# Transformer layer with gated recurrent attention, an MLP and routed experts

A Trainium2 kernel in raw Bass, and a series of changes to it. Each change is traced through the code, then its result is given.

The kernel writes one instruction stream per engine and orders them by hand with semaphores. A front stage normalises and projects 64 units of x (8 time blocks of 8 batch pairs), running 16 units ahead, and stores the results to `qkv_d` and `gat_d`; gpsimd, vector and scalar then run the recurrence step by step on `S` and store each block to `o_d`. Interleaved with the recurrence, `PHASES` schedules routing, the experts' gathers and scatters, and the back stage (`back_attn`, `back_mlp`, `back_sum`) that writes `out`. The eight PSUM banks are named and reused across phases, for example YB and LG for the outputs of the back stage. Loop bodies are traced once, so counters kept in Python, such as `count[0]` behind `link` and `relink`, have to return to the same value on every pass.

## The inputs

The reference program's inputs, by name, type and shape:

~~~text
L0_attn_x: float32 [16, 512, 256]
L0_attn_Wq: float32 [256, 256]
L0_attn_Wk: float32 [256, 256]
L0_attn_Wv: float32 [256, 256]
L0_attn_Wb: float32 [256, 16]
L0_attn_Wg: float32 [256, 16]
L0_attn_Wo: float32 [256, 256]
L0_attn_bo: float32 [256]
L0_attn_ln1_g: float32 [256]
L0_attn_ln1_b: float32 [256]
L0_attn_ln2_g: float32 [256]
L0_attn_ln2_b: float32 [256]
L0_attn_w1: float32 [256, 1024]
L0_attn_b1: float32 [1024]
L0_attn_w2: float32 [1024, 256]
L0_attn_b2: float32 [256]
L0_ffn_router_w: float32 [64, 256]
L0_ffn_w_gate: float32 [64, 256, 192]
L0_ffn_w_up: float32 [64, 256, 192]
L0_ffn_w_down: float32 [64, 192, 256]
L0_ffn_ws_gate_up: float32 [256, 384]
L0_ffn_ws_down: float32 [192, 256]
~~~

## The kernel

This version passes the check below. Parts that the changes do not touch are left out, as marked.

~~~python
from contextlib import ExitStack
import concourse.bass as bass
from concourse import mybir
ALU = mybir.AluOpType
ACT = mybir.ActivationFunctionType
AX = mybir.AxisListType
F32 = mybir.dt.float32
BF16 = mybir.dt.bfloat16
I32 = mybir.dt.int32
P = 128
B, T, D = 16, 512, 256
H, DH = 16, 16
DC = D // P
BLK = 64
NBLK = T // BLK
ST = 8
NB2 = B // 2
NT = NBLK * NB2
E, K, CAP = 64, 8, 128
F = 192
FH = F // 2
M = 4 * D
MC = M // P
TOK = B * T
XW = D + E
EPS = 1e-5
AHEAD = 2
RT = 4
S2 = DH * DH
ROUTE, EXPERTS, BACK2, BACK2_LATE, BACK1 = range(5)
PHASES = [(ROUTE, 0, 2), (EXPERTS, 2, 2), (BACK2, 4, 2), (BACK2_LATE, 6, 1), (BACK1, 7, 1)]
FST = 2 * 16
WLD = 10 * 16
BUF = 2
def layer(nc, x, Wq, Wk, Wv, Wb, Wg, Wo, bo, ln1_g, ln1_b, ln2_g, ln2_b, w1, b1, w2, b2,
          router_wT, w_gate, w_up, w_down, ws_gate_up, ws_down, out):
    ctx = ExitStack()
    with ctx:
        def sb(name, shape, dt=F32):
            return ctx.enter_context(nc.sbuf_tensor(name, shape, dt))
        def sem(name):
            return ctx.enter_context(nc.semaphore(name))
        qkv_d = nc.dram_tensor("qkv_d", (NBLK, B, 6, P, BLK), F32, kind="Internal").ap()
        gat_d = nc.dram_tensor("gat_d", (NBLK, B, 2, H, BLK), F32, kind="Internal").ap()
        o_d = nc.dram_tensor("o_d", (NBLK, B, 2, P, BLK), F32, kind="Internal").ap()
        xw_d = nc.dram_tensor("xw_d", (TOK + P, XW), F32, kind="Internal").ap()
        acc_d = nc.dram_tensor("acc_d", (TOK + P, D), F32, kind="Internal").ap()
        cum_d = nc.dram_tensor("cum_d", (E, BLK + TOK), F32, kind="Internal").ap()
# ... lines 49 to 90 left out
        S = [sb(f"S{h}", [P, ST, 2, S2]) for h in range(BUF)]
# ... lines 92 to 95 left out
        HS = ST // 2
# ... lines 97 to 104 left out
        REG = 12288
# ... lines 106 to 131 left out
        CW = BLK + 1
# ... lines 133 to 158 left out
        bank = [ctx.enter_context(nc.psum_tensor(f"bank{i}", [P, 512], F32)) for i in range(8)]
        FT, FQ, FV, TB, LG, G0, G1, YB = bank
        FRONT = (FT, FQ, FV)
# ... lines 162 to 164 left out
        xs_more = [sem(f"xs_more{i}") for i in range(BUF)]
        xs_used = sem("xs_used"); stats_in = sem("stats_in"); stats_done = sem("stats_done")
        pch = sem("pch"); vch = sem("vch"); ach = sem("ach")
        bias_mm = sem("bias_mm"); w_scaled = sem("w_scaled"); bias_done = sem("bias_done")
# ... lines 169 to 192 left out
        hT_done = sem("hT_done"); hT_ready = sem("hT_ready"); mid_done = sem("mid_done")
        gelu_done = sem("gelu_done"); out_done = sem("out_done"); fin_ready = sem("fin_ready")
        fin_st = [sem(f"fin_st{i}") for i in range(2)]
        passed = sem("passed")
        x_t = x.rearrange("(q b) (k t) d -> k q b t d", b=2, t=BLK)
        out_t = out.rearrange("(q b) (k t) d -> k q b t d", b=2, t=BLK)
# ... lines 199 to 210 left out
        def iteration(kb0, kb, jj, h):
            return (kb + kb0) * NB2 + jj * 2 + h
        def lookup(L):
            return (L >> 3) & 1, (L & 7) * ST
        UNITS_R = NT
        block = ctx.enter_context(nc.Block())
        def load_xs(queue, k, s, ld):
            for b in range(2):
                queue.dma_start(xs[s][BLK * b:BLK * (b + 1), :, :],
                                x_t[k].rearrange("q b t d -> b t q d")[b]).then_inc(ld[s], 16)
        @block.sync
        def _(sp):
# ... lines 223 to 231 left out
            def front_load(f, k, q, i):
                sp.dma_start(xt[i], x_t[k, q]).then_inc(xt_ld[i], 16)
            for i in range(2):
                front_load(i, 0, i, i)
            sp.dma_start(wo_s[:, :, :], Wo.rearrange("(c p) n -> p c n", p=P)).then_inc(const_ld, 16)
            sp.dma_start(rw_s[:, :, :], router_wT.rearrange("(c p) n -> p c n", p=P)).then_inc(const_ld, 16)
            sp.dma_start(wsgu_s[:, :, :], ws_gate_up.rearrange("(c p) n -> p c n", p=P)).then_inc(const_ld, 16)
            sp.dma_start(wsd_s[:, :, :], ws_down.rearrange("(c p) n -> p c n", p=FH)).then_inc(const_ld, 16)
            sp.dma_start(bo_s[:, :], bo.rearrange("(a n) -> a n", a=1)).then_inc(const_ld, 16)
            sp.dma_start(b2_s[:, :], b2.rearrange("(a n) -> a n", a=1)).then_inc(const_ld, 16)
            sp.dma_start(b1_in[:, :], b1.rearrange("(c p) -> p c", p=P), allow_slow_non_contiguous=True).then_inc(const_ld, 16)
            sp.wait_ge(consts, 5)
            sp.dma_start(xw_d[TOK:TOK + P, :], zeros[:, :]).then_inc(zero_st, 16)
            sp.dma_start(acc_d[TOK:TOK + P, :], zeros[:, 0:D]).then_inc(zero_st, 16)
            def front_store(f, k, q, i):
                sp.wait_ge(stg_ready, f + 1)
                sp.dma_start(qkv_st[k, q], stg[i].rearrange("p b i t -> p (b i) t")).then_inc(f_stored[i], 16)
                sp.dma_start(gat_st[k, q], gst[i].rearrange("p (b t) -> p b t", b=2)).then_inc(f_stored[i], 16)
            def load_window(k, par, jobs):
                for i in range(BUF):
                    sp.wait_ge(f_stored[i], jobs * (FST // 2))
                sp.sem_inc(passed, 1)
                for m in range(3):
                    for s in range(2):
                        sp.dma_start(win[m][:, par, s].rearrange("p d t -> p (d t)"), qkv_ld[k, m, s]).then_inc(win_ld, 16)
                for s in range(2):
                    for w in range(2):
                        sp.dma_start(gwin[:, par, s, w], gat_ld[k, s, w]).then_inc(win_ld, 16)
            def front_next(f, h):
                sp.wait_ge(xa_ready, f + 1)
                g_ = (f + 2) % NT
                front_load(f + 2, g_ // NB2, g_ % NB2, h)
            front_next(0, 0)
            with sp.Fori(0, AHEAD * NB2 // 2 - 1) as i:
                for h in range(2):
                    f = i * 2 + h
                    front_next(f + 1, 1 - h)
                    front_store(f, f // NB2, f % NB2, h)
            f = AHEAD * NB2 - 1
            front_next(f, 1)
            front_store(f - 1, AHEAD - 1, NB2 - 2, 0)
            front_store(f, AHEAD - 1, NB2 - 1, 1)
            load_window(0, 0, NB2)
            def route_load(I, k, q, h):
                for b in range(2):
                    sp.dma_start(x4[h][BLK * b:BLK * (b + 1), :, :], x_r[k, q, b]).then_inc(x4_ld[h], 16)
            def route_store(I, k, q, h):
                sp.wait_ge(w_ready, I + 1)
                sp.sem_inc(passed, 1)
                sp.wait_ge(acc_ready, (I + 1) * RT)
                for b in range(2):
                    sp.dma_start(xw_r[k, q, b], xw[h][BLK * b:BLK * (b + 1), :, :]).then_inc(r_stored[h], 16)
                    sp.dma_start(acc_r[k, q, b], acc4[h][BLK * b:BLK * (b + 1), :, :]).then_inc(r_stored[h], 16)
            def experts(n):
                for r in range(RT):
                    e = n * RT + r
                    sp.wait_ge(y_done, e + (UNITS_R - RT + 1))
                    sp.dma_start(ew_g[r], w_gate[e].rearrange("(c p) f -> p c f", p=P)).then_inc(ew_ld[r], 16)
                    sp.dma_start(ew_u[r], w_up[e].rearrange("(c p) f -> p c f", p=P)).then_inc(ew_ld[r], 16)
                    sp.dma_start(ew_d[r], w_down[e].rearrange("(c p) f -> p c f", p=FH)).then_inc(ew_ld[r], 16)
            def back_load(h, r, k, q):
                for g in range(2):
                    sp.dma_start(oT[h][r][:, g], o_ld[k, q, g]).then_inc(bk_ld[h][r], 16)
                sp.dma_start(xn_b[h][r], xw_t[k, q, :, :, 0:D]).then_inc(bk_ld[h][r], 16)
                sp.dma_start(ac_b[h][r], acc_t[k, q]).then_inc(bk_ld[h][r], 16)
            def back_store(c, r, k, q):
                sp.wait_ge(fin_ready, c + 1)
                sp.dma_start(out_t[k, q], fin[r]).then_inc(fin_st[r], 16)
            for phase, kb0, nb in PHASES:
                if phase == EXPERTS:
                    sp.wait_ge(cum_ready, 1)
                    sp.dma_start(cum_d[:, BLK:BLK + TOK], cum).then_inc(cum_st, 16)
                    sp.dma_start(cum_d[:, 0:BLK], zeros[0:E, 0:BLK]).then_inc(cum_st, 16)
                    sp.wait_ge(cum_st, 32)
                    cum_b = cum_d.rearrange("e (k j) -> k e j", j=BLK)
                    sp.dma_start(cur, cum_b[1:P + 1]).then_inc(cur_ld, 16)
                    sp.dma_start(prv, cum_b[0:P]).then_inc(cur_ld, 16)
                    sp.wait_ge(slots_ready, 1)
                if phase == ROUTE:
                    sp.wait_ge(stats_in, 2)
                    route_load(0, 0, 0, 0)
                if phase == BACK2:
                    sp.wait_ge(sc_done, 16 * E)
                    for r in range(RT):
                        sp.wait_ge(g_ld[0][r], 16 * (E // RT // 2 + 1))
                    sp.wait_ge(o_stored, 16)
                    sp.dma_start(w1_s, w1.rearrange("(c p) n -> p c n", p=P)).then_inc(mlp_ld, 16)
                    sp.dma_start(w2_s, w2.rearrange("(c p) n -> p c n", p=P)).then_inc(mlp_ld, 16)
                    for r in range(2):
                        back_load(0, r, 0, r)
                if phase == BACK1:
                    sp.wait_ge(o_stored, 7 * 16)
                    sp.wait_ge(fin_ready, 6 * NB2)
                    for r in range(2):
                        sp.wait_ge(bk_ld[0][r], 64 * 13)
                    back_load(0, 0, 6, 0)
                with sp.Fori(0, nb) as kb:
                    if phase != BACK1:
                        sp.wait_ge(act_staged, (kb + kb0) * NB2)
                        sp.wait_ge(pool_staged, (kb + kb0) * NB2)
                        sp.wait_ge(win_ld, (kb + (kb0 + 1)) * WLD)
                        load_window(kb + (kb0 + 1), (kb + (kb0 + 1)) & 1, (kb + (kb0 + 2)) * NB2)
                    with sp.Fori(0, NB2 // 2) as jj:
                        for h in range(2):
                            I = iteration(kb0, kb, jj, h)
                            j = jj * 2 + h
                            f = I + AHEAD * NB2
                            if phase in (ROUTE, EXPERTS, BACK2):
                                front_next(f, h)
                            if phase == ROUTE:
                                sp.wait_ge(acc_ready, I * RT)
                                n_ = (I + 1) % (2 * NB2)
                                route_load(I + 1, n_ // NB2, n_ % NB2, 1 - h)
                                front_store(f, f // NB2, f % NB2, h)
                                route_store(I, kb, j, h)
                            if phase == EXPERTS:
                                experts(kb * NB2 + j)
                                front_store(f, f // NB2, f % NB2, h)
                            if phase in (BACK2, BACK2_LATE):
                                n = (kb + (kb0 - 4)) * NB2 + j
                                n_ = (n + 1) % (3 * NB2)
                                sp.wait_ge(o_stored, (n_ // 4 + 1) * 16)
                                sp.sem_inc(passed, 1)
                                sp.wait_ge(fin_ready, n * 2)
                                for r in range(2):
                                    back_load(1 - h, r, n_ // 4, (n_ % 4) * 2 + r)
                                if phase == BACK2:
                                    front_store(f, f // NB2, f % NB2, h)
                                for r in range(2):
                                    back_store(n * 2 + r, r, n // 4, (n % 4) * 2 + r)
                            if phase == BACK1:
                                sp.wait_ge(fin_ready, j + 6 * NB2)
                                back_load(0, 1 - h, 6, (j + 1) % NB2)
                                back_store(j + 6 * NB2, h, 6, j)
            sp.wait_ge(o_stored, 16 * NBLK)
            for i in range(NB2 // 2 + 1):
                if i < NB2 // 2:
                    sp.wait_ge(fin_ready, 7 * NB2 + max(i - 1, 0) * 2)
                    if i == 1:
                        sp.wait_ge(bk_ld[0][0], 64 * (12 + 1 + 5))
                    for r in range(2):
                        back_load((i + 1) % 2, r, 7, i * 2 + r)
                if i:
                    for r in range(2):
                        back_store((i - 1) * 2 + r + 7 * NB2, r, 7, (i - 1) * 2 + r)
            for r in range(2):
                sp.wait_ge(fin_st[r], 16 * NT // 2)
                sp.wait_ge(r_stored[r], 64 * NB2)
            sp.wait_ge(zero_st, 32)
            for i in range(BUF):
                sp.wait_ge(f_stored[i], FST // 2 * NT)
                sp.wait_ge(xt_ld[i], 16 * (NT // 2 + 1))
        @block.gpsimd
        def _(pool):
            count = [0]
            def link(ins):
                count[0] += 1
                ins.then_inc(pch, 1)
                pool.wait_ge(pch, count[0])
            def relink():
                pool.wait_ge(pch, count[0])
                pool.sem_clear(pch)
                count[0] = 0
# ... lines 395 to 404 left out
            g.affine_select(out=ident[:, :], in_=ident[:, :], compare_op=ALU.not_equal, fill=1.0,
                            base=0, pattern=[[-1, P]], channel_multiplier=1).then_inc(consts, 1)
            pool.sem_inc(prod_done, 2)
            def power(o, a, which, n):
                return g.tensor_tensor(o, a, half_pow[:, which:which + 1].to_broadcast([P, n]), ALU.pow)
            def factors(part, lo, hi):
                n = hi - lo
                pool.wait_ge(stats_in, part + 1)
                link(g.tensor_scalar(tmp_st[:, lo:hi], var[:, lo:hi], EPS, None, ALU.add))
                link(power(rstd[:, lo:hi], tmp_st[:, lo:hi], 0, n))
# ... lines 415 to 422 left out
            def more_xs(i):
                for s in range(2):
                    pool.wait_ge(xs_used, i * 2 + (s - 1))
                    load_xs(pool, i * 2 + s, s, xs_more)
            more_xs(1)
            factors(0, 0, AHEAD * NB2)
            with pool.Fori(2, NBLK // 2) as i:
                more_xs(i)
            factors(1, AHEAD * NB2, NT)
            relink()
            def stage_values(L, h):
                par, t0 = lookup(L)
# ... lines 435 to 444 left out
            def stage_norm(L):
                pool.wait_ge(n2_ready, L + 1)
                power(nrm[:, :], n2[:, :], 1, ST * 2).then_inc(nrm_ready, 1)
# ... lines 448 to 472 left out
                link(g.tensor_tensor(r1[:, :, :], rp[:, :, 0:8], rp[:, :, 8:16], ALU.add))
                link(g.tensor_tensor(r2[:, :, :], r1[:, :, 0:4], r1[:, :, 4:8], ALU.add))
                link(g.tensor_tensor(r3[:, :, :], r2[:, :, 0:2], r2[:, :, 2:4], ALU.add))
                a = r3[:, :, :].rearrange("p (t s v) c -> p s v t c", t=HS, s=2)
                for s in range(2):
                    link(g.tensor_tensor(oblk[:, s, :, bass.ds(j * ST + lo, HS)], a[:, s, :, :, 0], a[:, s, :, :, 1], ALU.add))
            def gather(n, before, h):
                if before is not None:
                    pool.wait_ge(sc_done, before * 16)
                    pool.wait_ge(yw_ready, before)
                link(g.tensor_copy(idx4[h], idx_i[:, bass.ds(n * RT, RT)]))
                for r in range(RT):
                    g.indirect_dma_start(xg[h][r], None, xw_d[:, :],
                                         bass.IndirectOffsetOnAxis(ap=idx4[h][:, r:r + 1], axis=0)).then_inc(g_ld[h][r], 16)
            def scatter(e, r, h):
                pool.wait_ge(yw_ready, e + 1)
                pool.wait_ge(sc_done, e * 16)
                pool.sem_inc(passed, 1)
                g.indirect_dma_start(acc_d[:, :], bass.IndirectOffsetOnAxis(ap=idx4[h][:, r:r + 1], axis=0),
                                     yw[h][r], None, compute_op=ALU.add).then_inc(sc_done, 16)
            stage_values(0, 0)
            stage_norm(0)
            stage_keys(0, 0)
            stage_norm(1)
            for phase, kb0, nb in PHASES:
                if phase == EXPERTS:
                    pool.wait_ge(slots_ready, 1)
                    for i in range(BUF):
                        pool.wait_ge(r_stored[i], 64 * NB2)
                    pool.wait_ge(zero_st, 32)
                    gather(0, None, 0)
                    relink()
                def body(kb, jj, h, last=False, last2=False):
                    I = iteration(kb0, kb, jj, h)
                    j = jj * 2 + h
                    n = kb * NB2 + j
                    if not last:
                        stage_values(I + 1, 1 - h)
                        stage_keys(I + 1, 1 - h)
                    if not last2:
                        stage_norm(I + 2)
                    if phase == EXPERTS:
                        reads(I, h, 0, j, lambda: scatter(n * RT, 0, h))
                        scatter(n * RT + 1, 1, h)
                        gather((n + 1) % (E // RT), n * RT, 1 - h)
                    else:
                        reads(I, h, 0, j)
                    if phase == EXPERTS:
                        reads(I, h, 1, j, lambda: scatter(n * RT + 2, 2, h))
                        scatter(n * RT + 3, 3, h)
                    else:
                        reads(I, h, 1, j)
                with pool.Fori(0, nb) as kb:
                    if phase != BACK1:
                        with pool.Fori(0, NB2 // 2) as jj:
                            body(kb, jj, 0)
                            body(kb, jj, 1)
                            relink()
                    else:
                        with pool.Fori(0, NB2 // 2 - 1) as jj:
                            body(kb, jj, 0)
                            body(kb, jj, 1)
                            relink()
                        body(kb, NB2 // 2 - 1, 0, last2=True)
                        body(kb, NB2 // 2 - 1, 1, last=True, last2=True)
                        relink()
                    g.dma_start(o_st[kb + kb0], oblk[:, :, :, :].rearrange("p s v t -> p s (v t)")).then_inc(o_stored, 16)
            pool.wait_ge(o_stored, 16 * NBLK)
        @block.vector
        def _(dve):
            v = nc.vector
            count = [0]
            def mark(ins):
                count[0] += 1
                ins.then_inc(vch, 1)
                return count[0]
            def link(ins):
                dve.wait_ge(vch, mark(ins))
            def relink():
                dve.wait_ge(vch, count[0])
                dve.sem_clear(vch)
                count[0] = 0
            def statistics(i, ld, n):
                for s in range(2):
# ... lines 557 to 565 left out
                    dve.wait_ge(xs_used, i * 2 + (s + 1))
                    dve.sem_inc(passed, 1)
                relink()
            statistics(0, xs_ld, 32)
            dve.sem_inc(stats_in, 1)
            with dve.Fori(1, NBLK // 2) as i:
                statistics(i, xs_more, i * 32)
            dve.sem_inc(stats_in, 1)
            dve.sem_inc(h_ready, 1)
            link(v.memset(S[1][:, ST - 1], 0.0))
            dve.sem_inc(rec_done, 2)
            relink()
            def norms(L, h, part):
                if part == 0:
# ... lines 580 to 591 left out
            GUB = [None]
            def product(q, r):
                GUB[0] = (G0, G1)[r % 2]
                unit_product(q)
            def route_sum(q, r, h):
                dve.wait_ge(y_done, q + 1)
                v.tensor_tensor(acc4[h][:, r, :], YB[:, 0:D], x4[h][:, r, :], ALU.add).then_inc(acc_ready, 1)
            def top8(I):
                dve.wait_ge(lg_copied, I + 1)
                dve.sem_inc(passed, 1)
                for r in range(RT):
                    m = mark(v.max(mx[:, r, :], lg[:, r, :]))
# ... lines 604 to 626 left out
            def back_rstd(c, r):
                dve.wait_ge(sd_ready, c + 1)
                link(v.reciprocal(rs_b[:, r:r + 1], sd_b[:, r:r + 1]))
                v.scalar_tensor_tensor(nb_b[:, r:r + 1], mv_b[:, r, 0:1], -1.0, rs_b[:, r:r + 1],
                                       ALU.mult, ALU.mult).then_inc(nb_ready, 1)
            def back_sum(c, r, ob, half, use):
                dve.wait_ge(fin_st[r], use * 16)
                dve.wait_ge(out_done, c + 1)
                link(v.tensor_tensor(fin[r], ob[:, 0:D], x1[r], ALU.add))
                v.tensor_tensor(fin[r], fin[r], ac_b[half][r], ALU.add).then_inc(fin_ready, 1)
            OUTB = (YB, LG)
            def step(I, h, s, ready):
# ... lines 639 to 666 left out
            def slots():
# ... lines 668 to 676 left out
                dve.wait_ge(cur_ld, 32)
                relink()
                with dve.Fori(0, E // RT // 2) as i:
                    for a in range(2):
                        e0 = (i * 2 + a) * RT
# ... lines 682 to 687 left out
                    for a in range(2):
# ... lines 689 to 693 left out
                        v.scalar_tensor_tensor(sidx[:, bass.ds(e0, RT)], csum[a], -float(BLK), ps[:, :, BLK],
                                               ALU.add, ALU.add).then_inc(slot_used, 1)
                    relink()
                dve.wait_ge(slot_used, E // RT)
                link(v.tensor_scalar(sgei, sidx, float(TOK), None, ALU.is_ge))
                link(v.scalar_tensor_tensor(sidx, sgei, slot_col[:, 0:1], sidx, ALU.mult, ALU.add))
                v.tensor_copy(idx_i[:, :], sidx).then_inc(slots_ready, 1)
                relink()
            for L in range(2):
                norms(L, L, 0)
                norms(L, L, 1)
            relink()
            for phase, kb0, nb in PHASES:
                if phase == EXPERTS:
# ... lines 708 to 711 left out
                def body(kb, jj, h, ready, last2=False):
                    I = iteration(kb0, kb, jj, h)
                    j = jj * 2 + h
                    n = kb * NB2 + j
                    dve.wait_ge(pool_staged, I + 1)
                    dve.wait_ge(act_staged, I + 1)
                    dve.wait_ge(prod_done, I * 2)
                    ready[1] = (rec_done, I * 2 + 2)
                    if phase in (BACK2, BACK2_LATE):
                        m = n + (0 if phase == BACK2 else 2 * NB2)
                        c, rs, half, use = m * 2, (0, 1), h, m
                    elif phase == BACK1:
                        c, rs, half, use = j + (6 * NB2 - h), (h,), 0, jj + 24
                    for s in range(ST):
                        step(I, h, s, ready)
                        if s == 1 and not last2:
                            norms(I + 2, h, 0)
                        if s == 6 and not last2:
                            norms(I + 2, h, 1)
                        if phase in (ROUTE, EXPERTS):
                            q = n * RT + (0 if phase == ROUTE else UNITS_R)
                            r = {2: 0, 4: 1, 5: 2, 6: 3}.get(s)
                            if r is not None:
                                product(q + r, r)
                            r = {4: 0, 5: 1, 6: 2, 7: 3}.get(s)
                            if phase == ROUTE and r is not None:
                                route_sum(q + r, r, h)
                            if phase == ROUTE and s == 7:
                                top8(I)
                                top8_weights(I, h)
                        else:
                            if s == 0:
                                for r in rs:
                                    back_x1(c + r, r, half)
                            if s == 1:
                                for r in rs:
                                    back_rstd(c + r, r)
                            if s == 6 and len(rs) == 2:
                                back_sum(c, 0, OUTB[0], half, use)
                            if s == 7:
                                back_sum(c + rs[-1], rs[-1], OUTB[rs[-1]], half, use)
                def pair(kb, jj, last=False):
                    ready = [None, None]
                    body(kb, jj, 0, ready, last)
                    body(kb, jj, 1, ready, last)
                    relink()
                with dve.Fori(0, nb) as kb:
                    if phase != BACK1:
                        with dve.Fori(0, NB2 // 2) as jj:
                            pair(kb, jj)
                    else:
                        with dve.Fori(0, NB2 // 2 - 1) as jj:
                            pair(kb, jj)
                        pair(kb, NB2 // 2 - 1, last=True)
            with dve.Fori(0, NB2 // 4) as jj:
                for m in range(2):
                    c = (jj * 2 + m) * 2 + 7 * NB2
# ... lines 769 to 772 left out
                    for r in range(2):
                        back_sum(c + r, r, OUTB[r], 1 - m, jj * 2 + (28 + m))
                relink()
        @block.scalar
        def _(act):
            a_ = nc.scalar
            act.sem_inc(gelu_done, 1)
            act.wait_ge(raw_ld, 16 * 9)
            for c in range(DC):
# ... lines 782 to 794 left out
            def front_evac(f, i, banks, behind=0):
                act.wait_ge(fT_done, f + 1)
                act.wait_ge(qkv_done, f - behind)
                a_.activation(xaT[i].rearrange("p c t -> p (c t)"), banks[0][:, 0:DC * P], ACT.Copy).then_inc(xaT_ready, 1)
# ... lines 799 to 833 left out
            def unit_evac(q):
                act.wait_ge(t_done, q + 1)
                act.wait_ge(gu_done, q)
                a_.activation(gT[:, :, :].rearrange("p c t -> p (c t)"), TB[:, 0:DC * P], ACT.Copy).then_inc(gT_ready, 1)
            def unit_silu(q, r):
                act.wait_ge(gu_done, q + 1)
                act.wait_ge(h_ready, q + 1)
                a_.activation(sgu[:, :], (G0, G1)[r % 2][0:FH, 0:2 * P], ACT.Silu).then_inc(sg_ready, 1)
            def expert_out(e, r, h):
                act.wait_ge(y_done, e + (UNITS_R + 1))
                a_.activation(yw[h][r], YB[:, 0:D], ACT.Copy, scale=xg[h][r][:, bass.ds(e + D, 1)]).then_inc(yw_ready, 1)
            front_norm(0, 0, None)
            front_norm(1, 1, None)
            front_evac(0, 0, FRONT0[0])
            with act.Fori(0, AHEAD * NB2 // 2 - 1) as m:
                for i in range(2):
                    f = m * 2 + i
                    front_norm(f + 2, i, 1)
                    front_evac(f + 1, 1 - i, FRONT0[1 - i], 1)
                    front_out(f, i, FRONT0[i])
            f = AHEAD * NB2 - 1
            front_evac(f, 1, FRONT0[1], 1)
            front_out(f - 1, 0, FRONT0[0])
# ... lines 857 to 861 left out
            def back_sqrt(c, rs):
                act.wait_ge(ve_ready, c + len(rs))
                for r in rs:
                    a_.activation(sd_b[:, r:r + 1], ve_b[:, r:r + 1], ACT.Sqrt).then_inc(sd_ready, 1)
            def back_norm(c, r):
                act.wait_ge(nb_ready, c + 1)
                a_.activation(hb[r], x1[r], ACT.Identity, scale=rs_b[:, r:r + 1], bias=nb_b[:, r:r + 1]).then_inc(hb_ready, 1)
            def back_evac(c, r):
                act.wait_ge(hT_done, c + 1)
                a_.activation(hT[r].rearrange("p c t -> p (c t)"), (TB, LG)[r][:, D:2 * D], ACT.Copy).then_inc(hT_ready, 1)
# ... lines 872 to 877 left out
            for phase, kb0, nb in PHASES:
# ... lines 879 to 882 left out
                def body(kb, jj, h, last=False, last2=False):
                    I = iteration(kb0, kb, jj, h)
                    j = jj * 2 + h
                    n = kb * NB2 + j
                    f = I + AHEAD * NB2
                    if not last2:
                        stage_squares(I + 2)
                    if phase in (ROUTE, EXPERTS):
                        q = n * RT + (0 if phase == ROUTE else UNITS_R)
                        front_norm(f, h)
                        if phase == ROUTE:
                            route_norm(I, kb, j, h)
                        unit_evac(q)
                        front_evac(f, h, FRONT)
                        unit_silu(q, 0)
                        front_out(f, h, FRONT)
                        stage(I + 1, 1 - h)
                        unit_evac(q + 1)
                        unit_silu(q + 1, 1)
                        unit_evac(q + 2)
                        if phase == EXPERTS:
                            expert_out(n * RT, 0, h)
                        unit_silu(q + 2, 2)
                        unit_evac(q + 3)
                        if phase == EXPERTS:
                            expert_out(n * RT + 1, 1, h)
                        unit_silu(q + 3, 3)
                        if phase == EXPERTS:
                            expert_out(n * RT + 2, 2, h)
                            expert_out(n * RT + 3, 3, h)
                        else:
                            act.wait_ge(lg_done, I + 1)
                            act.wait_ge(w_ready, I)
                            a_.activation(lg.rearrange("p r e -> p (r e)"), LG[:, 0:RT * E], ACT.Copy).then_inc(lg_copied, 1)
                            act.wait_ge(negm_ready, I + 1)
                            for r in range(RT):
                                x_ = a_.activation(ex[:, r, :], lg[:, r, :], ACT.Exp, bias=negm[:, r:r + 1])
                            x_.then_inc(e_ready, 1)
                            act.wait_ge(mt_done, I + 1)
                            for r in range(RT):
                                x_ = a_.activation(maskT_v[:, j, kb, r],
                                                   LG[0:E, r * P:(r + 1) * P].rearrange("e (b t) -> e b t", b=2), ACT.Copy)
                            x_.then_inc(mT_ready, 1)
                        return
                    if phase == BACK1:
                        c, rs = j + (6 * NB2 - h), (h,)
                    else:
                        c, rs = n * 2 + (0 if phase == BACK2 else 4 * NB2), (0, 1)
                    if phase == BACK2:
                        front_norm(f, h)
                        front_evac(f, h, FRONT)
                    def between():
                        if phase == BACK2:
                            front_out(f, h, FRONT)
                        if not last:
                            stage(I + 1, 1 - h)
                    back_act(c, rs, between)
                def back_act(c, rs, between):
# ... lines 941 to 948 left out
                    for r in rs:
                        for half in range(2):
                            back_gelu(c + r, r, half)
                with act.Fori(0, nb) as kb:
                    if phase != BACK1:
                        with act.Fori(0, NB2 // 2) as jj:
                            body(kb, jj, 0)
                            body(kb, jj, 1)
                    else:
                        with act.Fori(0, NB2 // 2 - 1) as jj:
                            body(kb, jj, 0)
                            body(kb, jj, 1)
                        body(kb, NB2 // 2 - 1, 0, last2=True)
                        body(kb, NB2 // 2 - 1, 1, last=True, last2=True)
            with act.Fori(0, NB2 // 2) as i:
                back_act(i * 2 + 7 * NB2, (0, 1), None)
        @block.tensor
        def _(pe):
# ... lines 967 to 992 left out
            def unit_T(q, src):
                pe.wait_ge(gT_ready, q)
                for c in range(DC):
                    last = nc.tensor.transpose(TB[:, c * P:(c + 1) * P], src[:, c * P:(c + 1) * P], ident[:, :])
                last.then_inc(t_done, 1)
# ... lines 998 to 1006 left out
            def unit_y(q, wd, bias):
                pe.wait_ge(h_ready, q + 2)
                for c in range(2):
                    last = mm(YB[:, 0:D], hg_s[:, c, :], wd[:, c, :], start=(c == 0), stop=(c == 1 and bias is None))
                if bias is not None:
                    last = mm(YB[:, 0:D], ones[0:1, :], bias, start=False, stop=True)
                last.then_inc(y_done, 1)
            front_T(0, 0, FRONT0[0])
            front_T(1, 1, FRONT0[1], 1)
            front_mm(0, 0, FRONT0[0])
            with pe.Fori(0, AHEAD * NB2 // 2 - 1) as m:
                for i in range(2):
                    f = m * 2 + i + 2
                    front_T(f, i, FRONT0[i], 1)
                    front_mm(f - 1, 1 - i, FRONT0[1 - i], 1)
            front_mm(AHEAD * NB2 - 1, 1, FRONT0[1], 1)
            def route_T(h, q, r):
                pe.wait_ge(xn_ready, q + 1)
                unit_T(q, xw[h][:, r, :])
            def route_gu(I, q, r):
                pe.wait_ge(gT_ready, q + 1)
                if r == 0:
                    pe.wait_ge(mT_ready, I)
                for c in range(DC):
                    last = mm(LG[:, r * E:(r + 1) * E], gT[:, c, :], rw_s[:, c, :], start=(c == 0), stop=(c == DC - 1))
                if r == RT - 1:
                    last.then_inc(lg_done, 1)
                unit_gu(q, r, wsgu_s[:, :, 0:F], wsgu_s[:, :, F:2 * F])
            def route_y(q):
                pe.wait_ge(acc_ready, q)
                unit_y(q, wsd_s[:, :, :], b2_s[0:1, :])
            def expert_T(n, q, r, h):
                pe.wait_ge(g_ld[h][r], (n >> 1) * 16 + 16)
                unit_T(q, xg[h][r])
            def expert_gu(n, q, r):
                pe.wait_ge(gT_ready, q + 1)
                pe.wait_ge(ew_ld[r], n * 48 + 48)
                unit_gu(q, r, ew_g[r], ew_u[r])
            def expert_y(e, r):
                pe.wait_ge(yw_ready, e)
                unit_y(e + UNITS_R, ew_d[r], None)
            def back_attn(c, r, half, use):
                pe.wait_ge(bk_ld[half][r], use * 64 + 64)
                if r == 1:
                    pe.wait_ge(fin_ready, c - 1)
                bk = (TB, LG)[r]
                for g in range(2):
                    mm(bk[:, 0:D], oT[half][r][:, g].rearrange("p b t -> p (b t)"), wo_s[:, g, :], start=(g == 0), stop=False)
                mm(bk[:, 0:D], ones[0:1, :], bo_s[0:1, :], start=False, stop=True).then_inc(at_done, 1)
            def back_T(c, r):
                pe.wait_ge(hb_ready, c + 1)
                for i in range(DC):
                    last = nc.tensor.transpose((TB, LG)[r][:, D + i * P:D + (i + 1) * P], hb[r][:, i * P:(i + 1) * P], ident[:, :])
                last.then_inc(hT_done, 1)
            def back_mid(c, r, half):
                if half == 0:
                    pe.wait_ge(hT_ready, c + 1)
                pe.wait_ge(gelu_done, c * 2 + half)
                for i in range(MC // 2):
                    m = half * (MC // 2) + i
                    for k in range(DC):
                        last = mm((G0, G1)[half][:, i * P:(i + 1) * P], w1_s[:, k, m * P:(m + 1) * P], hT[r][:, k, :],
                                  start=(k == 0), stop=(k == DC - 1))
                last.then_inc(mid_done, 1)
            def back_out(c, r):
                pe.wait_ge(gelu_done, c * 2 + 3)
                if r == 0:
                    pe.wait_ge(fin_ready, c)
                for m in range(MC):
                    last = mm((YB, LG)[r][:, 0:D], mid[r][:, m, :], w2_s[:, m, :], start=(m == 0), stop=(m == MC - 1))
                last.then_inc(out_done, 1)
            def back_mlp(c, rs):
                for r in rs:
                    back_T(c + r, r)
                back_mid(c + rs[0], rs[0], 0)
                back_mid(c + rs[0], rs[0], 1)
                if len(rs) == 2:
                    back_mid(c + 1, 1, 0)
                    back_out(c, 0)
                    back_mid(c + 1, 1, 1)
                back_out(c + rs[-1], rs[-1])
            for phase, kb0, nb in PHASES:
                if phase == EXPERTS:
                    pe.wait_ge(mT_ready, 2 * NB2)
                    with pe.Fori(0, E // RT // 2) as i:
                        for a in range(2):
                            pe.wait_ge(onh_ready, i * 2 + (a + 1))
                            pe.wait_ge(slot_used, i * 2)
                            for r in range(RT):
                                last = mm((LG, TB)[a][:, r * CW:(r + 1) * CW], onh[a][:, r, :], diff[a][:, r, :], start=True, stop=True)
                            last.then_inc(slot_mm, 1)
                    pe.wait_ge(slot_used, E // RT)
                    pe.wait_ge(acc_ready, NT)
                if phase == BACK2:
                    pe.wait_ge(h_ready, NT + E + 1)
                    pe.wait_ge(yw_ready, E)
                    pe.wait_ge(mlp_ld, 32)
                    for m in range(MC):
                        for c in range(DC):
# ... lines 1106 to 1110 left out
                with pe.Fori(0, nb) as kb:
                    with pe.Fori(0, NB2 // 2) as jj:
                        for h in range(2):
                            I = iteration(kb0, kb, jj, h)
                            j = jj * 2 + h
                            n = kb * NB2 + j
                            f = I + AHEAD * NB2
                            if phase == ROUTE:
                                q = n * RT
# ... lines 1120 to 1134 left out
                                pe.wait_ge(lg_copied, I + 1)
                                pe.sem_inc(passed, 1)
                                for r in range(RT):
                                    last = nc.tensor.transpose(LG[0:E, r * P:(r + 1) * P], mk[:, r, :], ident[:, :])
# ... lines 1139 to 1155 left out
                            else:
# ... lines 1157 to 1166 left out
                                back_mlp(c, rs)
            with pe.Fori(0, NB2 // 4) as jj:
                for m in range(2):
                    c = (jj * 2 + m) * 2 + 7 * NB2
# ... lines 1171 to 1173 left out
_INS = ['L0_attn_x', 'L0_attn_Wq', 'L0_attn_Wk', 'L0_attn_Wv', 'L0_attn_Wb', 'L0_attn_Wg', 'L0_attn_Wo', 'L0_attn_bo',
# ... lines 1175 to 1177 left out
def kernel(**inputs):
    import numpy as _np
    import concourse.bacc as _bacc
    from concourse import mybir as _mybir
    from concourse.bass_utils import run_bass_kernel_spmd as _run
    nc = _bacc.Bacc("TRN2", target_bir_lowering=False, num_devices=1)
    arrays, args = {}, []
    for name in _INS:
# ... lines 1186 to 1190 left out
        args.append(nc.dram_tensor(f"in_{name}", a.shape, _mybir.dt.from_np(a.dtype), kind="ExternalInput").ap())
    out = nc.dram_tensor("out_0", (B, T, D), _mybir.dt.float32, kind="ExternalOutput").ap()
# ... lines 1193 to 1196 left out
~~~

## The check

Each version is built for the chip and then run in the instruction-level simulator with its race detector on. The run must end, and the outputs must be finite and agree with the reference within bounds. A version can fail by a data race (a PSUM bank conflict among them), a semaphore race, a deadlock, NaN or inf, wrong values, a read of memory that it has not written, or a refusal by the build. The simulator fills memory that was never written with NaN and refuses most reads of bytes that still belong to an earlier tile.

## Change 1, to the kernel above

~~~diff
--- before.py
+++ after.py
@@ -501,7 +501,6 @@
                         pool.wait_ge(r_stored[i], 64 * NB2)
                     pool.wait_ge(zero_st, 32)
                     gather(0, None, 0)
-                    relink()
                 def body(kb, jj, h, last=False, last2=False):
                     I = iteration(kb0, kb, jj, h)
                     j = jj * 2 + h
~~~

The change removes the gpsimd relink that followed gather(0, None, 0) ahead of the EXPERTS loop. Two things are to be checked: whether the pch values that link and relink wait for in the loop body are reached on every pass, with pch cleared at each pass's end, and whether the copy into idx4[0] completes before the indirect DMAs read it.

`link` raises `count[0]` while the program is traced and waits for `pch` to reach that number. `relink()` waits for the last number, clears `pch` and resets `count[0]`. ROUTE's last pass leaves both at 0, and `gather(0, None, 0)` brings both to 1. The EXPERTS body is traced once from there, so its first `link` waits for 2.

Pass 1 starts with `pch` at 1 and gets through; its `relink()` clears `pch`. Pass 2 starts at 0, the first `link` adds 1 and waits for 2. Everything else that adds to `pch` stands behind that wait in gpsimd's own stream. Pass 1 issued gathers 1 and 2, so `g_ld[1][0]` stands at 16. `expert_T` with n = 3 waits for 32, which needs gather 3, behind the stuck `link`. Tensor stops, and scalar and vector stop after it.

The copy into `idx4[0]` is itself linked: gpsimd waits for `pch` at 1 before the indirect DMAs, so that place holds. The kernel deadlocks.

Verdict: it deadlocks.

Result: the version deadlocked.

~~~text
DeadlockException: Deadlock detected!
simulate(): machine quiescent with 7 timeline(s) still parked — deadlock:
  Core 0: PL waits for an instruction of its own.
  The program has branches, so an instruction said to be still to come may never run.
  Core 0: PL is stuck at I-2224 (TensorTensor, kernel.py:474): pch (Sem110) is 1 and must be >= 2. PL I-2222 (TensorTensor, kernel.py:473) adds 1 on each pass of its loop, and PL is stuck in that loop at I-2224; 101 more instructions would add to it.
  Core 0: SP is stuck at I-9987 (FusedRegOps, just before kernel.py:248): stg_ready (Sem122) is 35 and must be >= 36. ACT I-7224 (Activation, kernel.py:807) adds 1 on each pass of its loop, and ACT is stuck in that loop at I-7384; 3 more instructions would add to it.
[cut]
~~~

## Change 2, to the kernel above

~~~diff
--- before.py
+++ after.py
@@ -261,16 +261,11 @@
                 sp.wait_ge(xa_ready, f + 1)
                 g_ = (f + 2) % NT
                 front_load(f + 2, g_ // NB2, g_ % NB2, h)
-            front_next(0, 0)
-            with sp.Fori(0, AHEAD * NB2 // 2 - 1) as i:
+            with sp.Fori(0, AHEAD * NB2 // 2) as i:
                 for h in range(2):
                     f = i * 2 + h
-                    front_next(f + 1, 1 - h)
+                    front_next(f, h)
                     front_store(f, f // NB2, f % NB2, h)
-            f = AHEAD * NB2 - 1
-            front_next(f, 1)
-            front_store(f - 1, AHEAD - 1, NB2 - 2, 0)
-            front_store(f, AHEAD - 1, NB2 - 1, 1)
             load_window(0, 0, NB2)
             def route_load(I, k, q, h):
                 for b in range(2):
@@ -351,7 +346,6 @@
                                 n = (kb + (kb0 - 4)) * NB2 + j
                                 n_ = (n + 1) % (3 * NB2)
                                 sp.wait_ge(o_stored, (n_ // 4 + 1) * 16)
-                                sp.sem_inc(passed, 1)
                                 sp.wait_ge(fin_ready, n * 2)
                                 for r in range(2):
                                     back_load(1 - h, r, n_ // 4, (n_ % 4) * 2 + r)
~~~

The change rolls sync's early front_next and front_store calls into one uniform loop, with each load no longer issued one step ahead, and drops the increment of passed between the o_stored and fin_ready waits. Two things are to be checked: whether each stg_ready count awaited needs only xt loads already issued, and whether the o_stored wait still orders back_load's reads of o_d after their stores.

Sync loads units 0 and 1 ahead of the loop, which covers f = 0 to 15. `front_next(f, h)` waits for `xa_ready` f + 1 and loads unit f + 2 into `xt[h]`; `front_store` then waits for `stg_ready` f + 1. The scalar engine's step runs `front_norm(f + 2, i, 1)`, `front_evac(f + 1, ...)` and `front_out(f, ...)` in that order. Staging unit f thus needs loads up to f + 2, and sync issued that one just before it blocks. Unit f + 3 is normalised only after `front_out(f, ...)`, so its later load delays no awaited count. This place holds.

Gpsimd stores block kb + kb0 of `o_d` and adds 16 to `o_stored`. `back_load` reads block n_ // 4, and the wait asks for (n_ // 4 + 1) * 16: n_ = 20 reads block 5 and needs 96, six stores. That wait and the one on `fin_ready` both still stand ahead of the DMAs in sync's stream. The dropped line added to `passed`, which neither wait names. The order stands.

Verdict: it passes the check.

Result: the version passed the check.

## Change 3, to the kernel above

~~~diff
--- before.py
+++ after.py
@@ -1070,8 +1070,6 @@
                 last.then_inc(mid_done, 1)
             def back_out(c, r):
                 pe.wait_ge(gelu_done, c * 2 + 3)
-                if r == 0:
-                    pe.wait_ge(fin_ready, c)
                 for m in range(MC):
                     last = mm((YB, LG)[r][:, 0:D], mid[r][:, m, :], w2_s[:, m, :], start=(m == 0), stop=(m == MC - 1))
                 last.then_inc(out_done, 1)
~~~

The change removes the tensor engine's wait on fin_ready before back_out with r == 0 writes YB. Two things are to be checked: whether the gelu_done wait already implies that back_sum has finished reading the previous result in YB, and whether the same ordering holds in BACK1 and the closing loop, where the grouping of c and r differs.

`back_out(c, 0)` writes YB, and past c = 0, where the removed wait asked for 0, `back_sum(..., OUTB[0], ...)` is what reads the previous result there. That read is inside a `link`, so vector waits for its completion before going on. In each vector body of BACK2 and BACK2_LATE, `back_rstd` runs at s == 1 and `back_sum` at s == 6 and 7, so `back_rstd(c, 0)` follows the previous body's sums. It raises `nb_ready` to c + 1; `back_norm` waits for that and raises `hb_ready`; `back_T` waits with `pe.wait_ge(hb_ready, c + 1)`. `back_mlp` runs `back_T` before `back_out`, so tensor knows the YB read is over even before it reaches the wait on `gelu_done`.

In BACK1 the unit is j + 48 for either h, with `back_rstd` at s == 1 and its one `back_sum` at s == 7. The unit before has been summed when `nb_ready` rises, and the last user of YB is two units back. Each closing iteration ends with its two `back_sum` calls, so the next iteration's `nb_ready` counts come after them. Both groupings keep the order.

Verdict: it passes the check.

Result: the version passed the check.
